# A change to a kernel

A Trainium2 kernel in Tile. Each change is traced through the code before it is run; then its result is given, and at the end why.

## The inputs

From the reference program:

~~~python
kernel_name = 'mk_conv_seq_d2_conv_nchw512_f4ee38'
~~~

The reference program's inputs, by name, type and shape:

~~~text
x: float32 [8, 512, 32, 32]
L0_conv_gn_weight: float32 [512]
L0_conv_gn_bias: float32 [512]
L0_conv_w_qkv: float32 [1536, 512]
L0_conv_b_qkv: float32 [1536]
L0_conv_w_proj: float32 [512, 512]
L0_conv_b_proj: float32 [512]
L1_conv_gamma: float32 [512]
L1_conv_beta: float32 [512]
L1_conv_q_w: float32 [512, 512]
L1_conv_q_b: float32 [512]
L1_conv_k_w: float32 [512, 512]
L1_conv_k_b: float32 [512]
L1_conv_v_w: float32 [512, 512]
L1_conv_v_b: float32 [512]
L1_conv_p_w: float32 [512, 512]
L1_conv_p_b: float32 [512]
~~~

## The kernel

This version passes the check below. Parts that the changes do not touch are left out, as marked.

~~~python
from contextlib import ExitStack
import concourse.bass as bass
import concourse.tile as tile
from concourse import mybir
from concourse.bass import ds, ts
from concourse.masks import make_identity
from concourse._compat import with_exitstack
F32 = mybir.dt.float32
I32 = mybir.dt.int32
AF = mybir.ActivationFunctionType
ALU = mybir.AluOpType
AX = mybir.AxisListType
# ... lines 13 to 19 stand in the diff
def two_attention_blocks_kernel(
    ctx: ExitStack,
    tc: tile.TileContext,
    x: bass.AP,
# ... lines 24 to 27 left out
):
    nc = tc.nc
    B, C, T = x.shape
    KC = C // P
    HT = T // 2
    NS = T // P
    const = ctx.enter_context(tc.tile_pool(name="const", bufs=1))
    small = ctx.enter_context(tc.tile_pool(name="small", bufs=3))
# ... lines 36 to 43 left out
    def matmul(*args, **kw):
        tc.keep_in_program_order(nc.tensor.matmul(*args, **kw))
    def transpose(*args):
        tc.keep_in_program_order(nc.tensor.transpose(*args))
# ... lines 48 to 54 left out
    dram = ctx.enter_context(tc.tile_pool(name="dram", bufs=1, space=bass.MemoryType.DRAM))
    products = {n: dram.tile([C, C], F32, name=f"product_{n}") for n in "mz"}
    weights = {"q": w[0], "k": w[1], "v": w[2], "p": w[3], **products}
    class GroupNorm:
        def __init__(self, layer, uid, pinned=False, halves=False):
# ... lines 60 to 62 left out
        def half_stats(self, c, half, xh):
            if self.st[c] is None:
                self.st[c] = small.tile([P, 2, 6], F32, tag="bnst", bufs=8, name=f"bnst_{self.uid}_{c}")
            stats = nc.vector.bn_stats(self.st[c][:, half, :], xh)
# ... lines 67 to 70 left out
        def stats(self, c, xt):
# ... lines 72 to 88 left out
        def affine(self, ps):
            self.over_group(ps, self.dv)
            ve = small.tile([P, KC], F32, tag="ve", name=f"ve_{self.uid}")
            nc.vector.tensor_scalar(ve, ps, EPS, None, ALU.add)
            rstd = small.tile([P, KC], F32, tag="rstd", name=f"rstd_{self.uid}")
            nc.gpsimd.tensor_tensor(rstd, ve, mhalf, ALU.pow)
            self.s = small.tile([P, KC], F32, tag="s", bufs=4, name=f"s_{self.uid}")
# ... lines 96 to 98 left out
            self.b = small.tile([P, KC], F32, tag="b", bufs=4, name=f"b_{self.uid}")
            nc.gpsimd.tensor_tensor(self.b, pcols(f"gn_b{self.layer}"), ms, ALU.subtract)
        def apply(self, engine, dst, src, c):
            s, b = self.s[:, c : c + 1], self.b[:, c : c + 1]
            if engine is nc.scalar:
                tc.keep_in_program_order(nc.scalar.activation(dst, src, AF.Identity, bias=b, scale=s))
            else:
                engine.tensor_scalar(dst, src, s, b, ALU.mult, ALU.add)
    def left_sums(lo, hi, s124, add, sub):
        n = len(lo)
        s1, s2, s4 = ([f(j) for j in range(n)] for f in s124)
        a11, a21, a12, a22 = [l[0] for l in lo], [l[1] for l in lo], [h[0] for h in hi], [h[1] for h in hi]
        steps = [lambda j=j: add(s1[j], a21[j], a22[j]) for j in range(n)]
        steps += [lambda j=j: sub(s2[j], s1[j], a11[j]) for j in range(n)]
        steps += [lambda j=j: sub(a21[j], a11[j], a21[j]) for j in range(n)]
        steps += [lambda j=j: sub(s4[j], a12[j], s2[j]) for j in range(n)]
        return {1: a11, 2: a12, 3: s4, 4: a22, 5: s1, 6: s2, 7: a21}, steps
    def right_sums(lo, hi, t124, sub):
        n = len(lo)
        t1, t2, t4 = ([f(j) for j in range(n)] for f in t124)
        b11, b12, b21, b22 = [l[0] for l in lo], [l[1] for l in lo], [h[0] for h in hi], [h[1] for h in hi]
        steps = [lambda j=j: sub(t1[j], b12[j], b11[j]) for j in range(n)]
        steps += [lambda j=j: sub(t2[j], b22[j], t1[j]) for j in range(n)]
        steps += [lambda j=j: sub(b12[j], b22[j], b12[j]) for j in range(n)]
        steps += [lambda j=j: sub(t4[j], b21[j], t2[j]) for j in range(n)]
# ... lines 124 to 129 stand in the diff
        rowpool = ctx.enter_context(tc.tile_pool(name="rows", bufs=3, space=bass.MemoryType.DRAM))
        stretches = B * (2 * KC + 1)
        all_rows = dram.tile([stretches, 2, 4, P], F32, name="all_rows")
        taken = []
        apool = ctx.enter_context(tc.tile_pool(name="kept", bufs=2, space=bass.MemoryType.DRAM))
        spool = ctx.enter_context(tc.tile_pool(name="spill", bufs=2, space=bass.MemoryType.DRAM))
        ps_acc = ctx.enter_context(tc.tile_pool(name="ps_acc", bufs=2, space=bass.MemoryType.PSUM))
        def big_tile(name, shape=(P, T)):
            return big.tile(list(shape), F32, tag="big", name=name)
        def pair_tile(name):
            return big_tile(name, (P, 2, HT))
        def acc_tile(name):
            return ps_acc.tile([P, HT], F32, tag="acc", name=name)
        ps_pools = []
        ps_stack = ctx.enter_context(ExitStack())
        def psum_pools(stage, bufs):
            finish()
            ps_stack.close()
            ps_pools[:] = [
                ps_stack.enter_context(
                    tc.tile_pool(name=f"ps_{stage}_{n}", bufs=bufs, space=bass.MemoryType.PSUM)
                ) for n in "abc"
            ]
        def load_x(b, c, what):
            t = big_tile(f"{what}_{b}_{c}")
            nc.sync.dma_start(t, x[b, c * P : (c + 1) * P, :])
            return t
        background = []
        def run_background(n):
            for _ in range(min(n, len(background))):
                background.pop(0)()
        tail = []
        def finish():
            while tail:
                tail.pop(0)()
        def wino(uid, mm, done, middle=(6, 2, 5, 7), hooks=(), after=(), back=2):
            hooks = list(hooks)
            ps, t1, u2, u3 = {}, {}, {}, {}
            bank = {1: "a", 2: "a", 6: "b", 7: "b", 4: "b", 5: "c", 3: "c"}
            def u_tile(what, i):
                return upool.tile([P, HT], F32, tag=f"{what}{i}", bufs=2 if what == "t" else 1, name=f"{what}{i}_{uid}")
# ... lines 171 to 173 left out
            def step(p):
                n = bank[p]
                for i in range(2):
                    start = (n, i) not in ps
                    if start:
                        ps[n, i] = ps_pools["abc".index(n)].tile([P, HT], F32, tag="ps", name=f"ps{n}{i}_{uid}")
                    mm(p, i, ps[n, i], start)
                    if p == 1:
                        t1[i] = u_tile("t", i)
                        nc.scalar.copy(t1[i], ps["a", i])
                    elif p == 2:
                        done(i, 0, 0, ps["a", i], None)
                    elif p == 6:
                        upper(u2, i, "u")
                    elif p == 7:
                        upper(u3, i, "w")
                        done(i, 1, 1, ps["c", i], u3[i])
                    elif p == 4:
                        done(i, 1, 0, ps["b", i], t1[i])
                    elif p == 3:
                        done(i, 0, 1, ps["c", i], u2[i])
                run_background(back)
                for f in hooks.pop(0) if hooks else ():
# ... lines 197 to 201 left out
            tail.extend([lambda: step(4), lambda: step(3), *after])
        wdram = {n: dram.tile([P, 7, 2, C // 2], F32, name=f"sums_{n}") for n in weights}
        def weight_factors(t):
            return {p: t[:, ORDER.index(p), :, :] for p in range(1, 8)}
        def prepare(n):
# ... lines 207 to 209 left out
            for p, kh, mh in ((1, 0, 0), (7, 0, 1), (4, 1, 1), (2, 1, 0)):
                load = nc.sync.dma_start(f[p], half(kh, mh))
                if n == "v":
                    tc.keep_in_program_order(load)
            _, steps = left_sums(
                [(f[1], f[7])], [(f[2], f[4])], (lambda j: f[5], lambda j: f[6], lambda j: f[3]),
                lambda *a: tc.keep_in_program_order(nc.vector.tensor_add(*a)),
                lambda *a: tc.keep_in_program_order(nc.vector.tensor_sub(*a)),
# ... lines 218 to 224 stand in the diff
                u = wpool.tile([P, 4, 7, P], F32, tag="w", name=f"prepare2_{n}")
                u = [u[:, i, :, :] for i in range(4)]
            else:
                u = [big_tile(f"prepare2_{n}_{i}", (P, 7, P)) for i in range(4)]
# ... lines 229 to 231 left out
            for dst, x, y, op in (
                (s1, a21, a22, ALU.add), (s2, s1, a11, ALU.subtract), (s3, a11, a21, ALU.subtract),
                (s4, a12, s2, ALU.subtract),
            ):
                tc.keep_in_program_order(engine.tensor_tensor(dst, x, y, op))
            for j, f in enumerate((a11, a12, s4, a22, s1, s2, s3)):
# ... lines 238 to 246 left out
        def load_weight(pin=lambda ins: ins):
            if uses:
                n = uses.pop(0)
                t = wpool.tile([P, 7 * C], F32, tag="w", name=f"w_{n[0]}_{len(uses)}")
                if isinstance(n, tuple):
# ... lines 252 to 254 left out
                    pin(nc.sync.dma_start(t, wdram2[n[0]][:, 4 * i : 4 + 3 * i]))
                else:
                    t = t.rearrange("p (i k m) -> p i k m", i=7, k=2)
                    pin(nc.sync.dma_start(t, wdram[n]))
                loaded.append((n, t))
        def weight_part(n):
            name, t = loaded.pop(0)
            assert name == n
            return t
        def weight(n):
            return weight_factors(weight_part(n))
        def image_factors(h, uid, sub=nc.vector.tensor_sub):
            tiles = [pair_tile(f"t{i}_{uid}") for i in (1, 2, 4)]
            halves = lambda t: (t[:, :HT], t[:, HT:])
            return right_sums(
                [halves(t) for t in h[:2]], [halves(t) for t in h[2:]],
                [lambda j, t=t: t[:, j, :] for t in tiles], sub,
            )
        def by_channel(wf, hf, uid, done, **kw):
            def mm(p, i, ps, start):
                for k in range(2):
                    matmul(ps, wf[p][:, k, ts(i, P)], hf[p][k], start=start and k == 0, stop=k == 1, skip_group_check=True)
            wino(uid, mm, done, **kw)
        def by_token(wf, hf, name, **kw):
            out = [big_tile(f"{name}_{j}", (P, 2, C)) for j in range(NS // 2)]
            def mm(p, i, ps, start):
                for jj in range(2):
                    for k in range(2):
                        matmul(
                            ps[:, ts(jj, C // 2)], hf[p][k][:, ts(2 * i + jj, P)], wf[p][:, k, :],
                            start=start and (jj, k) == (0, 0), stop=(jj, k) == (1, 1), skip_group_check=True,
                        )
            def done(i, r, c, ps, u):
                dst = out[2 * c + i][:, :, ts(r, C // 2)]
                src = ps.rearrange("p (a b) -> p a b", a=2)
                if u is None:
                    nc.scalar.copy(dst, src)
                else:
                    nc.vector.tensor_add(dst, src, u.rearrange("p (a b) -> p a b", a=2))
            wino(name, mm, done, **kw)
            return out
        def biased(out, bias):
            def done(i, r, c, ps, u):
                oc = 2 * r + i
                dst = out[oc][:, ts(c, HT)]
                if u is None:
                    nc.scalar.activation(dst, ps, AF.Identity, bias=bias[:, oc : oc + 1])
                else:
                    nc.vector.scalar_tensor_tensor(dst, ps, bias[:, oc : oc + 1], u, ALU.add, ALU.add)
            return done
        def channel_tiles(name):
            return [big_tile(f"{name}_{c}") for c in range(KC)]
        def conv(wf, hf, bias, name, **kw):
            out = channel_tiles(name)
            by_channel(wf, hf, name, biased(out, bias), **kw)
            return out
        def inner_factors(hf, uid, pin=lambda ins: ins, engine=nc.gpsimd):
            f, steps = {}, []
            for p in ORDER:
                t = big_tile(f"inner{p}_{uid}", (P, 4, 2 * P))
                t1, t2, t3, t4 = (t[:, i, :] for i in range(4))
                b11, b12, b21, b22 = (hf[p][k][:, ts(i, 2 * P)] for k in range(2) for i in range(2))
                f[p] = {1: b11, 2: b21, 3: b22, 4: t4, 5: t1, 6: t2, 7: t3}
                def make(engine=engine, ops=((t1, b12, b11), (t2, b22, t1), (t3, b22, b12), (t4, b21, t2))):
                    for dst, x, y in ops:
                        pin(engine.tensor_tensor(dst, x, y, ALU.subtract))
                steps.append(make)
            return f, steps
        def query_factors(f, uid):
            t = big_tile(f"inner_{uid}", (P, 4, 2 * P))
            s1, s2, s3, s4 = (t[:, i, :] for i in range(4))
            a11, a21, a12, a22 = (f[k][:, ts(i, 2 * P)] for k in range(2) for i in range(2))
            for dst, x, y, op in (
                (s1, a21, a22, ALU.add), (s2, s1, a11, ALU.subtract), (s3, a11, a21, ALU.subtract),
                (s4, a12, s2, ALU.subtract),
            ):
                tc.keep_in_program_order(nc.gpsimd.tensor_tensor(dst, x, y, op))
            return {1: a11, 2: a12, 3: s4, 4: a22, 5: s1, 6: s2, 7: s3}
        def inner_steps(uid, parity, k, mm, add, y, x, extra, after7, final, early=()):
# ... lines 334 to 339 left out
            def put(dst, n, at):
                if x is None:
                    (d,) = dst
                    nc.scalar.copy(d, ps[n])
                else:
                    add(dst, ps[n], x(*at))
            def step(j):
                if j == 1:
# ... lines 348 to 350 left out
                    nc.scalar.copy(ps["b"], ps["a"])
                elif j == 6:
                    mm(ps["b"], 6, False)
                    put([keep_tmp("u2", "u")], "b", (0, 1))
                    extra(0, 1, True, False)
                elif j == 2:
# ... lines 357 to 387 left out
        def conv2(n, f, bias, name, hooks=(), after=(), by_tokens=False):
# ... lines 389 to 397 left out
            def add(dst, ps, x):
# ... lines 399 to 408 left out
            def more(dst, x, y, r, cc):
                (d,), (x,), (y,) = (blocks([at], r, cc) for at in (dst, x, y))
                nc.gpsimd.tensor_tensor(d, x, y, ALU.add)
            def biased_half(i, c):
                if bias is not None:
                    for r in range(2):
                        oc = 2 * i + r
                        t = out[oc][:, ts(c, HT)]
                        tc.keep_in_program_order(nc.scalar.activation(t, t, AF.Identity, bias=bias[:, oc : oc + 1]))
            def pair(s, products, y, x, final):
                def written(r, cc):
                    to = blocks(y, r, cc)
                    if s < 3 or bias is None:
# ... lines 422 to 424 left out
                def mm(ps, j, start):
                    for i, p in enumerate(products):
                        wt = w[:, i, j - 1, :]
                        if not by_tokens:
                            matmul(ps[:, i, :], wt, f[p][j], start=start and i == 0, stop=True, skip_group_check=True)
                            continue
                        for h in range(2):
                            matmul(
                                ps[:, i, ts(h, P)], f[p][j][:, ts(h, P)], wt,
                                start=start and (i, h) == (0, 0), stop=True, skip_group_check=True,
                            )
                def extra(r, cc, read, done):
                    if products == (7,):
                        if read:
                            more((0, 1), (0, 1), (1, 1), r, cc)
                        if done:
                            more((1, 1), (1, 0), (1, 1), r, cc)
                inner_steps(
                    f"{name}_{s}", s % 2, len(products), mm, add, written, x and (lambda *at: blocks(x, *at)),
                    extra, hooks.pop(0) if hooks else (), final,
                )
            weights2 = [weight_part((n, 0))]
            pair(0, (1, 5), [(1, 0), (1, 1)], None, [])
            pair(1, (2, 6), [(0, 0), (0, 1)], [(1, 0), (1, 0)], [load_weight, lambda: biased_half(0, 0)])
            weights2.append(weight_part((n, 1)))
# ... lines 450 to 456 stand in the diff
                for i in range(4):
                    matmul(
                        sums[ts(i, 32), t, :, :], ones, totals[t][:, :, ts(i, P)],
                        start=t == 0, stop=t == n - 1, skip_group_check=True,
                    )
            rows = all_rows[len(taken) : len(taken) + n]
            taken.extend(totals)
            line = rpool.tile([P, 2, 2, P], F32, tag="line", bufs=1, name=f"line_{uid}")[:, :n]
            queue = direct or nc.sync
            lines = lambda d: d.rearrange("t j i n -> i (t j) n"), line[0:P:32].rearrange("p t a b -> p (t a) b")
            if direct:
# ... lines 468 to 474 stand in the diff
                flat = lambda t: t.rearrange("t j i n -> (t j i n)").rearrange("(p m) -> p m", p=P)
                queue.dma_start(cols, flat(raw_rows))
                recs = small.tile([P, 16], F32, tag="recs", name=f"recs_{uid}")[:, : n * 8]
                nc.vector.reciprocal(recs, cols)
                queue.dma_start(flat(rows), recs)
            if across:
                r = pair_tile(f"r_{uid}")
                for j in range(2):
                    row = rows[0, j : j + 1].rearrange("j i n -> j (i n)")
                    queue.dma_start(r[:, j, :], row.to_broadcast([P, HT]))
            else:
                r = rpool.tile([P, 2, HT], F32, tag="r", bufs=1, name=f"r_{uid}")[:, :n]
                for j in range(2):
                    row = rows[:, j : j + 1].rearrange("t o i n -> o t (i n)")
                    queue.dma_start(r[ts(j, 64)], row.to_broadcast([64, n, HT]))
            return r
# ... lines 491 to 502 stand in the diff
                            matmul(
# ... lines 504 to 518 stand in the diff
                            matmul(
                                av[ts(j, 64), :], v(s, 2 * hp + j),
# ... lines 521 to 530 stand in the diff
                    nc.scalar.copy(dst, av)
                    totals.append(total)
                    if hp < KC - 1 or store:
                        if tb == 0:
                            continue
                        dst = a[hp].rearrange("p (t n) -> p t n", t=2)
# ... lines 537 to 561 stand in the diff
            def blocks(at, r, cc):
                return [e[at[1], cc, at[0]][:, :, ts(r, 2 * P)]]
            def add(dst, ps, x):
                nc.vector.tensor_add(dst[0], ps, x[0])
            def more(dst, x, y, r, cc):
# ... lines 567 to 582 stand in the diff
                    for i in range(2):
                        matmul(
                            ps[:, i, :], f[p][j][:, ts(i, P)], g2[p][j], start=start and i == 0, stop=True, skip_group_check=True
                        )
                def extra(r, cc, read, written):
                    if p == 6 and written:
                        more((0, 1), (1, 0), (1, 1), r, cc)
                    if p == 7 and written:
                        more((1, 1), (1, 0), (1, 1), r, cc)
                inner_steps(
                    f"{uid}_{s}", s % 2, 2, mm, add, lambda *at: blocks(y, *at), x and (lambda *at: blocks(x, *at)),
# ... lines 594 to 614 stand in the diff
            def mm(p, i, ps, start):
                for k in range(4):
                    matmul(
                        ps, zf[p][k // 2][:, k % 2, ts(i, P)], ef[p][k], start=start and k == 0, stop=k == 3, skip_group_check=True
                    )
            def done(i, row, c, ps, u):
                oc = 2 * row + i
                o = acc_tile(f"o_{uid}_{oc}_{c}") if (row, c) == (1, 1) else ps
                if u is not None:
                    nc.vector.tensor_add(o, ps, u)
                nc.vector.tensor_mul(o, o, r[:, c, :])
                xh = xt[oc][:, ts(c, HT)]
# ... lines 627 to 634 stand in the diff
        def ps_tile(n, name):
            return acc_tile(name) if n == "acc" else ps_pools["abc".index(n)].tile([P, HT], F32, tag="ps", name=name)
        def spread(f, n):
# ... lines 638 to 645 stand in the diff
                for o in range(KC):
                    transpose(pt[o][:, ts(kc, P)], wt[kc][:, ts(o, P)], ident[0])
            spread(lambda o, copy: tc.keep_in_program_order(copy(t[o], pt[o])), KC)
            return t
        def product(lhs, rhs, nm, hooks=(), bank="a"):
            hooks = dict(hooks)
            ts_ = [pair_tile(f"prod{nm}_{h}") for h in range(2)]
            for ic in range(KC):
                ps = ps_tile(bank, f"ps_w{nm}_{ic}")
                for kc in range(KC):
                    matmul(ps, lhs[kc][:, ts(ic, P)], rhs[kc], start=(kc == 0), stop=(kc == KC - 1))
                    if ic * KC + kc in hooks:
                        hooks[ic * KC + kc]()
                nc.scalar.copy(ts_[ic // 2][:, ic % 2, :], ps)
                if ic % 2:
                    nc.sync.dma_start(
                        products[nm][ts(ic // 2, C // 2), :].rearrange("(kc p) o -> p kc o", p=P), ts_[ic // 2]
                    )
        def bias_products(lhs):
            n = len(lhs)
            ps = acc_tile("ps_bias")
            for kc in range(KC):
                for i, (m, vec) in enumerate(lhs):
                    matmul(ps[32 * i : 32 * i + 1, :], pcol(vec, kc), m[kc], start=(kc == 0), stop=(kc == KC - 1))
            row = big_tile("bias_rows")
            rows = dram.tile([n, C], F32, name="bias_rows_dram")
            for i in range(n):
                nc.vector.tensor_copy(row[32 * i : 32 * i + 1, :C], ps[32 * i : 32 * i + 1, :])
            nc.sync.dma_start(rows, row[0 : 32 * n : 32, :C])
            cols = const.tile([P, n, KC], F32, name="bias_cols")
            for i in range(n):
# ... lines 677 to 690 stand in the diff
            hf, steps = image_factors(h0, "h0_0")
            def normed():
                norm.affine(acc_tile("gvar_0_0")[:, :KC])
                for c in range(KC):
                    norm.apply(nc.scalar if c % 2 else nc.gpsimd, h0[c], h0[c], c)
# ... lines 696 to 703 stand in the diff
            for n in "qk":
                background.extend(first[n][1])
            v = by_token(weight_factors(first["v"][0]), hf, "v0_0", middle=(2, 5, 6, 7), back=4)
            finish()
            run_background(len(background))
# ... lines 709 to 711 left out
            background.extend(lambda c=c: norm1.stats(c, x1[c]) for c in range(len(x1)))
            q = conv(weight_factors(first["q"][0]), hf, pcols("bq0"), "q0_0")
            keep2("q", first["q"][0])
            keep2("k", first["k"][0])
            t, steps = prepare("m")
            k = conv(weight_factors(first["k"][0]), hf, pcols("bk0"), "k0_0", hooks=[[], [], [], [], steps])
            finish()
# ... lines 719 to 725 stand in the diff
            keep2("p", p0)
            keep("p", p0)
            bias = bias_products([(wk, "bq1"), (raw_p, "bv1"), (raw_p0, "bv0")])
            product(wv, raw_p, "z", bank="b")
            norm1.affine(acc_tile("gvar_0_1")[:, :KC])
# ... lines 731 to 738 stand in the diff
                ],
            }
            return lambda s, head: v[s // 2][:, s % 2, ts(head, 64)], q, k, norm1, later
# ... lines 742 to 744 left out
        def load_again(b, c, what):
            t = big_tile(f"{what}_{b}_{c}")
            nc.sync.dma_start(t, spills[b][c])
            return t
        def all_background():
            run_background(len(background))
        def begun(load, norm, b, what):
            t = [None] * KC
            def start(c):
                t[c] = load(b, c, what)
# ... lines 755 to 758 left out
        def factors_ahead(h, loads, applies, uid):
            made, hooks = {}, [[] for _ in range(5)]
            def begin():
                for f in loads:
                    f()
                hf, t = image_factors(h, uid)
                made["inner"], inner = inner_factors(hf, uid)
                hooks[1] += applies[:1]
                hooks[2] += [applies[1], inner[0], *t[:2]]
                hooks[3] += [*applies[2:], inner[1], *t[2:4]]
                hooks[4] += [*inner[2:4], lambda: background.extend([*t[4:6], *inner[4:6], *t[6:], inner[6]])]
            hooks[0].append(begin)
            return hooks, made
        def projection(b, af, xt, hooks=()):
            norm = GroupNorm(1, f"1_{b}", pinned=b > 0)
            stats, rest = [], []
            def residual(i, r, c, ps, u):
                oc = 2 * r + i
                xh = xt[oc][:, ts(c, HT)]
                tc.keep_in_program_order(
# ... lines 779 to 790 left out
            def store():
# ... lines 792 to 794 left out
            by_channel(
                weight("p"), af, f"p_{b}", residual, middle=(5, 6, 7, 2), hooks=[[], [], hooks, [], [add_rest]],
                after=[load_weight, store],
            )
            return norm, stats
        def projection2(b, inner, hooks):
# ... lines 801 to 805 left out
            def store():
# ... lines 807 to 809 left out
            stats = [lambda c=c: norm.stats(c, xt[c]) for c in range(KC)]
# ... lines 811 to 844 left out
        def layer1_scores(b, inner, hooks=()):
# ... lines 846 to 848 left out
            gf, gsteps = left_sums(
                [halves(t) for t in g[:2]], [halves(t) for t in g[2:]], [lambda j, t=t: t[:, j, :] for t in stiles],
                lambda *a: tc.keep_in_program_order(nc.vector.tensor_add(*a)),
                lambda *a: tc.keep_in_program_order(nc.vector.tensor_sub(*a)),
            )
            return gf, gsteps
        def layer1_rest(b, inner, gf, gsteps, stats, hooks, ahead):
            first = query_factors(gf[1], f"1_1_{b}")
            total, ef = scores1(inner, gf, gsteps, first, f"1_{b}", stats)
            state = {}
            def sums():
                state["r"] = reciprocals([total], f"1_{b}", True, nc.sync)
            z = by_token(
                weight("z"), hf, f"z1_{b}", hooks=[*hooks, [sums]], back=3,
                after=[load_weight, lambda: background.extend(zsteps)],
# ... lines 864 to 866 left out
            stiles = [big_tile(f"sz{i}_{b}", (P, 2, 2, C // 2)) for i in (1, 2, 4)]
# ... lines 868 to 873 left out
        here = lambda *t: tc.keep_in_program_order(nc.vector.tensor_sub(*t))
        x1, plan = None, {}
        for b in range(B):
            extra = [[] for _ in range(2 * 2 * KC)]
            for i, fs in later.items():
                extra[i] += fs
            later = {}
            last = b + 1 == B
            if b > 0:
                h, uid = x1, f"h1_{b - 1}"
            else:
                h, loads, applies = begun(load_x, norm0, 1, "h0")
                uid = "h0_1"
                for f in loads:
                    f()
                plan = {2 * c + 3: [f] for c, f in enumerate(applies)}
# ... lines 890 to 905 stand in the diff
            psum_pools(f"attention_{b}", 1)
            if last:
                scaled, _ = attention0(b, q, k, v, a, extra)
                for f in steps[4:7]:
# ... lines 910 to 912 left out
                for f in ih:
                    f()
                norm1, stats = projection(b, af, xt, [*scaled, steps[7]])
                gf, gsteps = layer1_scores(b - 1, inner)
                _, _, mean, affine = norm_hooks(norm1, f"1_{b}")
                h, loads, applies = begun(load_again, norm1, b, "h1")
                ahead = [loads, *([f] for f in applies)]
                layer1_rest(b - 1, inner, gf, gsteps, stats, [[], mean, [], affine], ahead)
# ... lines 921 to 928 stand in the diff
                gf, gsteps = layer1_scores(b - 1, inner)
                h, loads, applies = begun(load_x, norm0, b + 1, "h0")
                ahead, made = factors_ahead(h, loads, applies, f"h0_{b + 1}")
                ahead[0][:0], ahead[3][:0] = scaled[:1], scaled[1:]
                layer1_rest(b - 1, inner, gf, gsteps, [], [[]] * 4, ahead)
                v, norm0 = values(b + 1, made["inner"])
                inner = made["inner"]
            else:
                v, norm0 = values(1, inner, [[], [], [], [lambda: [f() for f in scaled]]])
            again = [None] * KC
            def load_a(c):
                again[c] = big_tile(f"again_{b}_{c}")
                nc.sync.dma_start(again[c], kept[c])
            inner_a = {}
            def factors_of_a():
                af, t = image_factors(again, f"a_{b}")
                f, ia = inner_factors(af, f"a_{b}", tc.keep_in_program_order)
                inner_a.update(f)
                for f in (*t[:2], ia[0]):
                    f()
                q_hooks[0] += [ia[1], *t[2:4], ia[2]]
                q_hooks[1] += [ia[3], *t[4:6]]
                q_hooks[3] += [ia[4]]
                p_hooks[0] += [*t[6:], ia[5], ia[6]]
            q_hooks, p_hooks = ([[] for _ in range(4)] for _ in range(2))
            q, k = keys_and_queries(
                b + 1, inner, norm0, [lambda c=c: load_a(c) for c in range(KC)], [factors_of_a], q_hooks
            )
            x1, plan = projection2(b, inner_a, p_hooks)
        hf, steps = image_factors(h, f"h1_{B - 1}")
        inner, sums2 = inner_factors(hf, f"h1_{B - 1}")
        for f in steps + sums2:
            f()
        gf, gsteps = layer1_scores(B - 1, inner)
        layer1_rest(B - 1, inner, gf, gsteps, [], [[]] * 4, ())
        finish()
        assert len(taken) == stretches
        every = big_tile("every_row", (P, stretches * 8))
        nc.sync.dma_start(every, all_rows.rearrange("s j i n -> (s j i n)").rearrange("(p m) -> p m", p=P))
        good = small.tile([P, 2], F32, tag="good", name="good")
        for i, (op, limit, within) in enumerate(
            ((ALU.min, RECIPROCALS_MIN, ALU.is_ge), (ALU.add, RECIPROCALS_MAX, ALU.is_le))
        ):
            extreme = small.tile([P, 1], F32, tag="extreme", name=f"extreme{i}")
            nc.vector.tensor_reduce(extreme, every, AX.X, op)
# ... lines 974 to 978 left out
        nc.vector.tensor_scalar(flag, ps[0:1, 0:1], -1.0, float(P), ALU.mult, ALU.add)
    def general_path(b, ctx):
        imgs = ctx.enter_context(tc.tile_pool(name="gimg", bufs=1))
        qkpool = ctx.enter_context(tc.tile_pool(name="gqka", bufs=1))
        work = ctx.enter_context(tc.tile_pool(name="gwork", bufs=2))
        ps_sc = ctx.enter_context(tc.tile_pool(name="gps_sc", bufs=2, space=bass.MemoryType.PSUM))
        ps_acc = ctx.enter_context(tc.tile_pool(name="gps_acc", bufs=2, space=bass.MemoryType.PSUM))
        wpool = ctx.enter_context(tc.tile_pool(name="gw", bufs=2))
        ident = qkpool.tile([P, P], F32, tag="ident", name="g_ident")
        make_identity(nc, ident)
# ... lines 989 to 993 left out
            return ps_acc.tile([P, HT], F32, tag="acc", name=name)
# ... lines 995 to 1052 left out
        for hp in range(KC):
# ... lines 1054 to 1103 left out
def kernel(**inputs):
# ... lines 1105 to 1108 left out
    B, C, H, W = x.shape
    NH, KC = 8, C // P
# ... lines 1111 to 1131 left out
    args = [nc.dram_tensor(n, a.shape, mybir.dt.from_np(a.dtype), kind="ExternalInput").ap() for n, a in arrays.items()]
    args.append(nc.dram_tensor("out", (B, C, H * W), F32, kind="ExternalOutput").ap())
# ... lines 1134 to 1137 left out
~~~

## The check

Each version is built for the chip and then run in the instruction-level simulator with its race detector on. The run must end, and the outputs must be finite and agree with the reference within bounds. A version can fail by a data race, a semaphore race, a deadlock, NaN or inf, wrong values, a read of memory that it has not written, or a refusal by the build. The simulator fills memory that was never written with NaN and refuses most reads of bytes that still belong to an earlier tile. Tile gives a tile its slot at its first write; tiles of one tag take their slots in the order in which the code first writes them, while other ready work may be reordered; a deadlock over slots is found when the kernel is built.

## Change 1, to the kernel above

~~~diff
--- before.py
+++ after.py
@@ -13,7 +13,7 @@
 P = 128
 EPS = 1e-5
 ORDER = (1, 5, 2, 6, 7, 3, 4)
-NBIG = 34
+NBIG = 26
 RECIPROCALS_MIN, RECIPROCALS_MAX = 1e-20, 1e20
 PARAMS = ["gn_w0", "gn_b0", "bq0", "bk0", "bv0", "bp0", "gn_w1", "gn_b1", "bq1", "bk1", "bv1", "bp1"]
 @with_exitstack
@@ -124,6 +124,8 @@
         return {1: b11, 2: b21, 3: b22, 4: t4, 5: t1, 6: t2, 7: b12}, steps
     def main_path(ctx):
         big = ctx.enter_context(tc.tile_pool(name="big", bufs=NBIG))
+        epool = ctx.enter_context(tc.tile_pool(name="epool", bufs=1))
+        exps = epool.tile([P, 9, 2, HT], F32, tag="exps", name="exps")
         wpool = ctx.enter_context(tc.tile_pool(name="wpool", bufs=3))
         upool = ctx.enter_context(tc.tile_pool(name="upool", bufs=1))
         rpool = ctx.enter_context(tc.tile_pool(name="rpool", bufs=2))
@@ -218,7 +220,7 @@
             )
             return t, steps
         def keep(n, t):
-            nc.sync.dma_start(wdram[n], t)
+            return nc.sync.dma_start(wdram[n], t)
         wdram2 = {n: dram.tile([P, 7, 7, P], F32, name=f"sums2_{n}") for n in "qkmvp"}
         def keep2(n, t, engine=nc.gpsimd):
             if engine is nc.gpsimd:
@@ -450,7 +452,7 @@
             pair(2, (7,), [(1, 0)], [(0, 1)], [lambda: biased_half(1, 1)])
             pair(3, (3, 4), [(0, 1), (1, 0)], [(0, 1), (1, 0)], [load_weight, *after])
             return out
-        def reciprocals(totals, uid, across, direct=None):
+        def reciprocals(totals, uid, across, direct=None, copy=nc.vector.tensor_copy):
             n = len(totals)
             sums = acc_tile(f"sums_{uid}")[:, : n * 2 * P].rearrange("p (t a b) -> p t a b", t=n, a=2)
             for t in range(n):
@@ -468,7 +470,7 @@
                 nc.vector.reciprocal(line, sums)
                 queue.dma_start(lines[0](rows), lines[1])
             else:
-                nc.vector.tensor_copy(line, sums)
+                copy(line, sums)
                 raw_rows = rowpool.tile([n, 2, 4, P], F32, tag=f"rows{n}", name=f"rows_{uid}")
                 queue.dma_start(lines[0](raw_rows), lines[1])
                 cols = small.tile([P, 16], F32, tag="cols", name=f"cols_{uid}")[:, : n * 8]
@@ -491,12 +493,16 @@
         def attention0(b, q, k, v, a, extra, store=None):
             n = 0
             scaled, totals, behind = [], [], []
+            sums, due = [], {}
+            after_sc, whole = exps[:, 4], lambda lo, hi: exps[:, lo:hi].rearrange("p s j n -> p (j n) s")
             for hp in range(KC):
                 for tb in (0, 1) if hp < KC - 1 or store else (1, 0):
                     uid = f"0_{b}_{hp}_{tb}"
                     total = pair_tile(f"sum_{uid}")
-                    es = []
-                    for s in range(NS):
+                    flat = total.rearrange("p j n -> p (j n)")
+                    stretch = n // NS
+                    es = [exps[:, s + s // 4] for s in range(NS)]
+                    for s, e in enumerate(es):
                         sc = ps_pools[(0, 2, 1)[n % 3]].tile([P, 2, HT], F32, tag="sc", name=f"sc_{uid}_{s}")
                         n += 1
                         for j in range(2):
@@ -504,15 +510,19 @@
                                 sc[:, j, :], k[hp][ts(j, 64), ts(s, P)], q[hp][ts(j, 64), ts(tb, HT)],
                                 start=True, stop=True,
                             )
-                        e = pair_tile(f"e_{uid}_{s}")
                         nc.scalar.activation(e, sc, AF.Exp, scale=(C // 8) ** -0.5)
-                        if s == 1:
+                        if store:
+                            if s == 3:
+                                nc.vector.tensor_reduce(after_sc.rearrange("p j n -> p (j n)"), whole(0, 4), AX.X, ALU.add)
+                            elif s == NS - 1:
+                                nc.vector.tensor_reduce(flat, whole(4, 9), AX.X, ALU.add)
+                        elif s == 1:
                             nc.vector.tensor_add(total, es[0], e)
                         elif s > 1:
                             nc.vector.tensor_add(total, total, e)
-                        es.append(e)
-                    for f in extra.pop(0) if extra else ():
+                    for f in [*sums, *(extra.pop(0) if extra else ())]:
                         f()
+                    sums = []
                     av = acc_tile(f"av_{uid}")
                     for s in range(NS):
                         for j in range(2):
@@ -521,10 +531,10 @@
                                 es[s][:, j, :], start=(s == 0), stop=(s == NS - 1),
                             )
                     after = extra.pop(0) if extra else []
-                    if not (store and hp == KC - 1):
+                    if store:
+                        after = [*after, *due.pop(stretch, ())]
+                    else:
                         after, scaled = [*scaled, *after], []
-                    elif tb == 1:
-                        after, scaled = [*after, *scaled], []
                     for f in after:
                         f()
                     dst = a[hp][:, ts(tb, HT)]
@@ -537,25 +547,28 @@
                     else:
                         dst = dst.rearrange("p (t n) -> p t n", t=1)
                     direct = store is None and (hp, tb) == (KC - 1, 0)
-                    engine = nc.gpsimd if hp == KC - 1 and not direct else nc.vector
+                    engine = nc.gpsimd if store or hp == KC - 1 and not direct else nc.vector
                     scaled = []
                     def scale(hp=hp, dst=dst, totals=totals, uid=uid, direct=direct, engine=engine, scaled=scaled):
-                        r = reciprocals(totals, uid, False, nc.scalar if direct else None)
+                        copy = nc.scalar.copy if store and hp < KC - 1 else nc.vector.tensor_copy
+                        r = reciprocals(totals, uid, False, nc.scalar if direct else None, copy)
                         scaled.append(lambda: tc.keep_in_program_order(engine.tensor_tensor(dst, dst, r, ALU.mult)))
                         if store:
                             scaled.append(lambda: store(hp))
                     totals = []
-                    if store and hp == KC - 1:
+                    if not store:
+                        scale()
+                    elif hp < KC - 1:
+                        sums.append(scale)
+                        due[stretch + 2] = scaled
+                    else:
                         behind.append(scale)
-                    else:
-                        scale()
-            assert not extra
+            assert not extra and not sums and not due
             return scaled, behind
         def scores1(f, gf, gsteps, first, uid, stats):
             scale = C**-0.5
-            e = {(c, cc, r): pair_tile(f"e_{uid}_{c}{cc}{r}") for r in range(2) for c in range(2) for cc in range(2)}
+            e = {(c, cc, r): exps[:, 5 * r + 2 * c + cc] for r in range(2) for c in range(2) for cc in range(2)}
             total = pair_tile(f"sum_{uid}")
-            parts = [pair_tile(f"sum{r}_{uid}") for r in range(2)]
             g2 = {1: first}
             def factors(p):
                 g2[p] = query_factors(gf[p], f"{p}_{uid}")
@@ -567,16 +580,15 @@
                 tc.keep_in_program_order(
                     nc.gpsimd.tensor_tensor(blocks(dst, r, cc)[0], blocks(x, r, cc)[0], blocks(y, r, cc)[0], ALU.add)
                 )
-            def exps(r, c):
+            def exponentials(r, c):
                 for cc in (1, 0):
                     nc.scalar.activation(e[c, cc, r], e[c, cc, r], AF.Exp, scale=scale)
-            def add_up(r, c):
-                on = lambda dst, x, y: lambda: tc.keep_in_program_order(nc.gpsimd.tensor_tensor(dst, x, y, ALU.add))
-                if r == c:
-                    return [on(parts[r], e[c, 0, r], e[c, 1, r])]
+            def add_up(r):
+                every = exps[:, 5 * r : 5 * r + 4].rearrange("p s i n -> p n (s i)")
                 return [
-                    *(on(parts[r], parts[r], e[c, cc, r]) for cc in range(2)),
-                    on(total[:, r, :], parts[r][:, 0, :], parts[r][:, 1, :]),
+                    lambda n=n: tc.keep_in_program_order(
+                        nc.vector.tensor_reduce(total[:, r, ts(n, P)], every[:, ts(n, P), :], AX.X, ALU.add)
+                    ) for n in range(HT // P)
                 ]
             def product(s, p, y, x, before, small, after7=(), final=()):
                 def mm(ps, j, start):
@@ -594,21 +606,20 @@
                     extra, after7, final, [lambda: background.extend(small), *(lambda q=q: factors(q) for q in before)],
                 )
             product(0, 1, (1, 0), None, [2], stats[:3] + gsteps[:2])
-            product(1, 2, (0, 0), (1, 0), [5], gsteps[2:4], (), [lambda: exps(0, 0)])
+            product(1, 2, (0, 0), (1, 0), [5], gsteps[2:4], (), [lambda: exponentials(0, 0)])
             product(2, 5, (1, 1), None, [6, 4], gsteps[4:] + stats[3:5])
             product(3, 6, (1, 0), (1, 0), [7, 3], [])
             product(4, 7, (1, 0), (1, 0), [], stats[5:7])
-            product(5, 3, (0, 1), (0, 1), [], stats[7:10] + add_up(0, 0), [lambda: exps(1, 1)], [lambda: exps(0, 1)])
+            product(5, 3, (0, 1), (0, 1), [], stats[7:10], [lambda: exponentials(1, 1)], [lambda: exponentials(0, 1)])
             product(
-                6, 4, (1, 0), (1, 0), [], stats[10:] + add_up(1, 1) + add_up(0, 1), (),
-                [lambda: exps(1, 0), lambda: background.extend(add_up(1, 0) + steps)],
+                6, 4, (1, 0), (1, 0), [], stats[10:] + add_up(0), (),
+                [lambda: exponentials(1, 0), lambda: background.extend(add_up(1) + steps)],
             )
             t = [[pair_tile(f"t{n}_{uid}_{cc}") for cc in range(2)] for n in (1, 2, 4)]
-            engines = [nc.vector] * 4 + [nc.gpsimd] * 4
             fs, steps = right_sums(
                 [(e[0, cc, 0], e[0, cc, 1]) for cc in range(2)], [(e[1, cc, 0], e[1, cc, 1]) for cc in range(2)],
                 [lambda cc, n=n: t[n][cc] for n in range(3)],
-                lambda *a: engines.pop(0).tensor_tensor(*a, ALU.subtract),
+                lambda *a: tc.keep_in_program_order(nc.gpsimd.tensor_tensor(*a, ALU.subtract)),
             )
             return total, {p: [x[:, i, :] for x in fs[p] for i in range(2)] for p in fs}
         def values1(b, zf, ef, r, xt, uid, hooks):
@@ -627,8 +638,8 @@
                 nc.vector.scalar_tensor_tensor(xh, o, obias[1][:, oc : oc + 1], xh, ALU.add, ALU.add)
                 nc.sync.dma_start(out[b, oc * P : (oc + 1) * P, ts(c, HT)], xh)
             wino(f"av_{uid}", mm, done, middle=(2, 5, 6, 7), hooks=hooks, back=4)
-        def raw(n, i):
-            ts_ = [pair_tile(f"raw{n}_{h}") for h in range(2)]
+        def raw(n, i, slot=None):
+            ts_ = [pair_tile(f"raw{n}_{h}") if slot is None else exps[:, slot + h] for h in range(2)]
             for kc in range(KC):
                 nc.sync.dma_start(ts_[kc // 2][:, kc % 2, :], w[i, ts(kc, P), :])
             return [ts_[kc // 2][:, kc % 2, :] for kc in range(KC)]
@@ -638,8 +649,8 @@
             for i in range(n):
                 f(i, nc.scalar.copy if i % 2 else nc.vector.tensor_copy)
         ident = []
-        def natural(wt, nm, banks):
-            ts_ = [pair_tile(f"nat{nm}_{h}") for h in range(2)]
+        def natural(wt, nm, banks, slot):
+            ts_ = [exps[:, slot + h] for h in range(2)]
             t = [ts_[o // 2][:, o % 2, :] for o in range(KC)]
             pt = [ps_tile(banks[o // 2], f"tr_w{nm}_{o}") for o in range(KC)]
             for kc in range(KC):
@@ -677,14 +688,14 @@
                 nc.sync.dma_start(cols[:, i, :], rows[i].rearrange("(c p) -> p c", p=P))
             return [cols[:, i, :] for i in range(n)]
         def prologue():
-            ident.append(big_tile("ident", (P, P)))
+            ident.append(exps[:, 4, 0, :P])
             make_identity(nc, ident[0])
-            raw_k = raw("k", 5)
-            raw_q = raw("q", 4)
+            raw_k = raw("k", 5, 0)
+            raw_q = raw("q", 4, 2)
             h0 = [load_x(0, c, "h0") for c in range(KC)]
             first = {n: prepare(n) for n in "vqk"}
-            wk = natural(raw_k, "k", ("a", "b"))
-            wq = natural(raw_q, "q", ("c", "acc"))
+            wk = natural(raw_k, "k", ("a", "b"), 5)
+            wq = natural(raw_q, "q", ("c", "acc"), 7)
             norm = GroupNorm(0, "0_0", pinned=True)
             for c in range(KC):
                 norm.stats(c, h0[c])
@@ -696,8 +707,8 @@
             product(
                 wq, wk, "m", {6: lambda: norm.group_mean(acc_tile("gmean_0_0")[:, :KC]), 9: normed},
             )
-            raw_v = raw("v", 6)
-            raw_p = raw("p", 7)
+            raw_v = raw("v", 6, 0)
+            raw_p = raw("p", 7, 2)
             for f in first["v"][1]:
                 f()
             background.extend(steps)
@@ -719,7 +730,7 @@
             p0, p0_steps = prepare("p")
             raw_p0 = raw("p0", 3)
             keep2("m", t)
-            wv = natural(raw_v, "v", "bc")
+            wv = natural(raw_v, "v", "bc", 7)
             norm1.group_mean(acc_tile("gmean_0_1")[:, :KC])
             for f in p0_steps:
                 f()
@@ -731,8 +742,8 @@
             t, steps = prepare("z")
             load = lambda: load_weight(tc.keep_in_program_order)
             later = {
-                1: steps, 2: [lambda: keep("z", t), load, load], 5: [load],
-                12: [
+                3: steps, 4: [lambda: tc.keep_in_program_order(keep("z", t)), load], 8: [load], 12: [
+                    load,
                     lambda: tc.keep_in_program_order(nc.vector.tensor_copy(ubias, bias[0])),
                     lambda: tc.keep_in_program_order(nc.vector.tensor_add(obias[1], bias[1], pcols("bp1"))),
                     lambda: tc.keep_in_program_order(nc.vector.tensor_add(obias[0], bias[2], pcols("bp0"))),
@@ -890,16 +901,15 @@
             for i, fs in plan.items():
                 extra[i] += fs
             a = channel_tiles(f"a0_{b}")
-            hf, t = image_factors(h, uid, here)
+            on_pool = lambda *t: tc.keep_in_program_order(nc.gpsimd.tensor_tensor(*t, ALU.subtract))
+            hf, t = image_factors(h, uid, here if last else on_pool)
             inner, ih = inner_factors(hf, uid, tc.keep_in_program_order)
-            V = nc.vector
             af, steps = image_factors(a, f"a_{b}", here)
             if last:
                 plan = {9: t[:2], 11: t[2:4], 13: [*t[4:6], *steps[:2]], 15: [*t[6:], *steps[2:4]]}
             else:
                 plan = {
-                    9: [*t[:2], lambda: ih[0](V)], 11: [*t[2:4], lambda: ih[1](V), lambda: ih[3](V)],
-                    13: [lambda: ih[2](V)], 15: t[4:],
+                    9: [*t[:2], ih[0]], 11: [*t[2:4], ih[1], ih[3]], 13: [ih[2], *t[4:6], ih[4]], 15: [*t[6:], ih[5]],
                 }
             for i, fs in plan.items():
                 extra[i] += fs
@@ -921,8 +931,7 @@
                 break
             kept = apool.tile([KC, P, T], F32, tag="kept", name=f"kept_{b}")
             scaled, behind = attention0(b, q, k, v, a, extra, lambda hp: nc.sync.dma_start(kept[hp], a[hp]))
-            for f in ih[4:]:
-                f()
+            ih[6]()
             psum_pools(f"products_{b}", 2)
             tail.extend(behind)
             if b > 0:
~~~

### Trace

1. Hunks in order.
- `NBIG` 34 to 26: slots of tag `big`.
- New pool `epool` with one tile `exps`, [P, 9, 2, HT].
- `keep` returns its DMA.
- `reciprocals` takes a `copy` engine for `line` from PSUM `sums`.
- `attention0`: `es` become slices of `exps`; with `store`, two `tensor_reduce` calls replace the adds; `scale` is deferred through `sums` and `due`; the multiply moves to GpSimd.
- `scores1`: `e` lives in `exps`, `parts` is removed, `add_up` becomes VectorE reduces, `right_sums` runs on GpSimd.
- `raw`, `natural`, `ident` use `exps` slots 0-1, 2-3, 4, 5-6, 7-8.
- `later` moves to indices 3, 4, 8, 12.
- The main loop moves `t` and `ih` to GpSimd, with `ih[4]` and `ih[5]` inside attention and `ih[6]` after.

2. Shapes and space. `product` copies a C-wide result into `ts_[..][:, ic % 2, :]`, so HT = C = 512, T = 1024, NS = 8, KC = 4. A `big` slot is 4096 B per partition. Eight slots fewer frees 32768 B; `exps` takes 9 × 4096 = 36864 B. Net growth is 4096 B. The sizes of `const` and several `upool` tags are left out, so the total cannot be formed.

3. Are the attention sums complete? `s + s // 4` gives slots 0, 1, 2, 3, 5, 6, 7, 8. At s = 3 `whole(0, 4)` is reduced into slot 4. At s = 7 `whole(4, 9)` reads that partial sum plus slots 5-8 into `flat`. All eight terms are counted once, and slot 4 is written at s = 3 before the read at s = 7. The inner step is 1024 elements, below the 32768 that the Trainium skill, "SBUF — State Buffer", gives as too large for the step field. The next stretch overwrites slot 0 through the same tile, so Tile orders it after the reduce and the `av` matmuls.

4. Does the deferral close? `scale` is queued at stretches 1, 3, 5, runs from `sums` at 2, 4, 6, and fills the same list that `due[3]`, `due[5]`, `due[7]` hold. Each is popped in `after` at that stretch, so `assert not extra and not sums and not due` holds. GpSimd multiplies `dst` by `r`, both SBUF. `nc.scalar.copy(line, sums)` reads PSUM on ScalarE, which is allowed.

5. `scores1`. Slots `5 * r + 2 * c + cc` are 0-3 and 5-8. `add_up(r)` sums over c, cc and i, the same terms that `parts` summed. `add_up(0)` stands where `add_up(0, 1)` stood, after `exponentials(0, 1)`. `add_up(1) + steps` traces the reduce before `sub(b12[j], b22[j], b12[j])` overwrites `e[0, cc, 1]`. The values match.

6. Prologue slots. `raw_v` reuses 0-1 after `natural(raw_k, ...)` has read them; `raw_p` reuses 2-3 likewise. `wv` overwrites `wq` in 7-8 after `product(wq, wk, "m")`. `wk` in 5-6 survives to `bias_products`, which precedes attention. `ident` in slot 4 is last read by `natural(raw_v, ...)`. No live slice is overwritten.

7. Factor order. With `ORDER = (1, 5, 2, 6, 7, 3, 4)`, `ih[4]` is p = 7, placed after `t[4:6]`; `ih[5]` is p = 3, needing only `b22`; `ih[6]` is p = 4, after `t[6:]`. Every input is written first.

8. Do 26 slots hold attention with `store`? At stretch 7 the live tiles are q3, k3, four `v`, a2, a3, four `h`, three `t`, six `inner`, two `total`: 23. This stage shed eight `e` tiles and fits.

9. Does a stage that never held `e` fit? `keys_and_queries(b + 1, inner, norm0, [load_a...], [factors_of_a], q_hooks)` runs already for b = 0, and the diff moves none of its tiles to `exps`. Its body and the `out` allocation of `conv2` are left out. The call and the `hooks`/`after` parameters of `conv2` indicate a first convolution with the loads as hooks and `factors_of_a` at its end, then a second with `q_hooks`, which `factors_of_a` fills. Live at the end of the first convolution:
- four `h`, three `t` and seven `inner` tiles, since `f[p]` points into both `hf[p]` and its own tile and the second convolution reads every p again: 14;
- `v` for image b + 1, held until the next attention: 4;
- the first convolution's output: 4;
- `again`: 4.
The sum is 26, so the pool is full, taking `conv2` outputs as four `big` tiles like `channel_tiles` and `by_token`.

10. First writes that follow, in code order: (1) `t1` of `a` by `t[:2]`; (2) `ia[0]`; (3, 4) the two output tiles written by `pair(0, (1, 5), [(1, 0), (1, 1)], ...)`; (5, 6, 7) `q_hooks[0] += [ia[1], *t[2:4], ia[2]]`; (8, 9) the output tiles of `pair(1, (2, 6), [(0, 0), (0, 1)], ...)`. Nothing is released before pair 0 ends, so 26 + 7 = 33 tiles are wanted there, which agrees with the passing `NBIG = 34`.

11. What can be released? Pair 0's matmuls free at best `inner1`, `inner5` and `t1`: three slots, taken by requests 1 to 3. Pair 1's matmuls free at best `inner2`, `inner6` and `t2`: six in all, serving requests up to 6. The `h` tiles stay, because they hold `hf[7]` and `hf[3]`. Request 7 then needs a release from `pair(2, (7,), [(1, 0)], [(0, 1)], ...)`. Its evacuation is `add(dst, ps[n], x(*at))` with x = (0, 1), which lies in the tiles of requests 8 and 9. Those queue behind request 7, since one tag is first written in code order. At j = 6, `put([keep_tmp("u2", "u")], "b", (0, 1))` cannot run. The later steps of `inner_steps` are left out; in `wino` products 7 and 4 follow 6 in bank "b", and `matmul` is pinned by `keep_in_program_order`. On that pattern `inner7` is never fully read and no seventh slot comes free. `v`, `again` and the first output still have readers further on. The cycle is closed.

12. Remaining place: `later`. Index 3 runs the `z` steps, 4 stores and loads, 8 and 12 load: three loads as before, the first after `keep("z", t)`. No fault shows in the printed lines.

13. Weighing. Steps 3 to 8 and 12 close. The 4096 B of growth could exceed SBUF, but that is only possible, as the total cannot be formed. The shortage in steps 9 to 11 follows from counts in printed lines, matches the old constant, and does not depend on the schedule, although part of `conv2` is left out. The forecast is a deadlock over `big` slots, found when the kernel is built, with a refusal for space as the second candidate.

Verdict before the run: it deadlocks (chance of passing: 12 in 100).

### Result

The version deadlocked.

~~~text
DeadlockException: Deadlock detected!
Tile inner1_a_0_1688 (needed by I-1697, InstTensorTensor from kernel.py::322) is waiting for a slot of tag 'big' of pool 'big' (bufs=26); all of that tag's slots are held by again_0_0_1605, again_0_1_1607, again_0_2_1609, again_0_3_1611, h0_1_0_725, h0_1_1_727, h0_1_2_729, h0_1_3_731, inner1_h0_1_740, inner2_h0_1_742, inner3_h0_1_745, inner4_h0_1_746, inner5_h0_1_741, inner6_h0_1_743, inner7_h0_1_744, k0_1_0_1528, k0_1_1_1529, k0_1_2_1530, k0_1_3_1531, t1_a_0_1685, t2_h0_1_738, t4_h0_1_739, v0_1_0_1323, v0_1_1_1324, v0_1_2_1325, v0_1_3_1326.
Tile w_p_73_1791 (needed by I-1792, InstDMACopy from kernel.py::257) is waiting for a slot of tag 'w' of pool 'wpool' (bufs=3); all of that tag's slots are held by w_p_74_1718, w_q_75_1624, w_q_76_1549.
If the tiles on a line above must be live at the same time, raise bufs= for their tag or give some of them another tag.
  line 1143, in kernel: with tile.TileContext(nc) as tc:
~~~

## Trying a fix

Steps 9 to 11 found it; the message stops at request 2, inner1_a_0, not 7. The 26 holders are again 4, h0_1 4, inner 7, k0_1 4, v0_1 4, t2, t4 and t1_a_0. w_p_73 likely waits behind them. Idle exps must take over slots.

~~~diff
--- before.py
+++ after.py
@@ -311,8 +311,11 @@
             by_channel(wf, hf, name, biased(out, bias), **kw)
             return out
-        def inner_factors(hf, uid, pin=lambda ins: ins, engine=nc.gpsimd):
-            f, steps = {}, []
+        def inner_factors(hf, uid, pin=lambda ins: ins, engine=nc.gpsimd, spare=()):
+            f, steps, spare = {}, [], list(spare)
             for p in ORDER:
-                t = big_tile(f"inner{p}_{uid}", (P, 4, 2 * P))
+                if spare:
+                    t = exps[:, spare.pop(0)].rearrange("p j n -> p (j n)").rearrange("p (i n) -> p i n", i=4)
+                else:
+                    t = big_tile(f"inner{p}_{uid}", (P, 4, 2 * P))
                 t1, t2, t3, t4 = (t[:, i, :] for i in range(4))
                 b11, b12, b21, b22 = (hf[p][k][:, ts(i, 2 * P)] for k in range(2) for i in range(2))
@@ -947,10 +950,10 @@
             again = [None] * KC
             def load_a(c):
-                again[c] = big_tile(f"again_{b}_{c}")
+                again[c] = exps[:, c].rearrange("p j n -> p (j n)")
                 nc.sync.dma_start(again[c], kept[c])
             inner_a = {}
             def factors_of_a():
                 af, t = image_factors(again, f"a_{b}")
-                f, ia = inner_factors(af, f"a_{b}", tc.keep_in_program_order)
+                f, ia = inner_factors(af, f"a_{b}", tc.keep_in_program_order, spare=range(4, 9))
                 inner_a.update(f)
                 for f in (*t[:2], ia[0]):
~~~

Nine tiles move into exps, between its uses by attention and layer 1. Then 22 tiles are live as k ends; t1, two q outputs and t2 make 26, without waiting for a release. Pair 0 then frees three slots. The order rests on finish() tracing old readers first, likely in the left-out lines. Space is unchanged from the failing version; a later stage, such as layer1_rest for b > 0, could still lack slots or SBUF could overflow. Chance of passing: 66 in 100.

The patched version passed the check.

The run confirms that nine slots of `exps` make up the shortage; it was not run on a chip. It cures the fault: no order is loosened. It gives up some overlap: the loads of `again` wait for earlier readers of `exps`, and the next attention's exponentials for `projection2`. That `finish()` runs first was a guess at left-out lines.

## Why change 1 failed

The rule comes from the message: tiles that must be live together need that many slots of their tag. The stage around `keys_and_queries(b + 1, ...)` moved nothing into `exps`, so it paid for the eight slots without using the nine that replaced them. Before the change `NBIG = 34` protected these lines.

On a chip. The build stops while the instructions are being ordered, so no program exists and nothing reaches a chip.

On a chip. The build stops while the instructions are being ordered, so no program exists and nothing reaches a chip.

The trace in hindsight. The forecast was right, and step 9 decided it: its 26 tiles match the message, except that `t1_a_0` stands where it counted `t1_h0_1`.

Step 10 is false in "Nothing is released before pair 0 ends": `t1_h0_1` is released while `inner1_h0_1` and `inner5_h0_1` are still held. Step 11 placed the stop at "Request 7", but the build stopped at request 2. One slot came free, not the six allowed "at best". By the order in step 10, the output tiles of pair 0 are requests 3 and 4, so they queue behind request 2, and pair 0 cannot end to release `inner1_h0_1` and `inner5_h0_1`. That link is inferred, because the lines of `inner_steps` that write these tiles are left out.

Steps 9 to 11 rested on left-out lines of `keys_and_queries`, `conv2` and `inner_steps`; the message confirms four `k0_1` tiles in `big`. The space doubt of step 2 is settled: the patched version keeps `NBIG = 26` and `exps`, and it builds.

To carry over. When a change lowers `bufs` of a shared tag, count the live tiles of that tag in every stage that uses it, not only in the stage whose tiles moved elsewhere. Where the count reaches `bufs`, check whether the next release depends on a tile that is first written later in code order.
